# A change to a kernel

A Trainium2 kernel in Tile. Each change is traced through the code before it is run; then its result is given, and at the end why.

## The inputs

From the reference program:

~~~python
kernel_name = 'mk_conv_attn_hybrid_d2_conv_nchw128_9bfef1'
~~~

The reference program's inputs, by name, type and shape:

~~~text
x: float32 [4, 128, 64, 64]
L0_conv_seed_tok_w: float32 [8, 128]
L0_conv_seed_tok_b: float32 [8]
L0_conv_seed_detok_w: float32 [128, 8]
L0_conv_seed_detok_b: float32 [128]
L0_conv_sm_in_w: float32 [66, 8]
L0_conv_sm_in_b: float32 [66]
L0_conv_sm_conv_w: float32 [48, 3]
L0_conv_sm_conv_b: float32 [48]
L0_conv_sm_A_log: float32 [2]
L0_conv_sm_D: float32 [2]
L0_conv_sm_dt_bias: float32 [2]
L0_conv_sm_rms_w: float32 [16]
L0_conv_sm_out_w: float32 [8, 16]
L0_conv_cm_in_w: float32 [2, 196, 16]
L0_conv_cm_in_b: float32 [2, 196]
L0_conv_cm_conv_w: float32 [2, 160, 3]
L0_conv_cm_conv_b: float32 [2, 160]
L0_conv_cm_A_log: float32 [2, 4]
L0_conv_cm_D: float32 [2, 4]
L0_conv_cm_dt_bias: float32 [2, 4]
L0_conv_cm_rms_w: float32 [2, 32]
L0_conv_cm_out_w: float32 [2, 16, 32]
L0_conv_cross_W: float32 [8, 8]
L0_conv_norm1_w: float32 [128]
L0_conv_norm1_b: float32 [128]
L0_conv_norm2_w: float32 [128]
L0_conv_norm2_b: float32 [128]
L0_conv_fc1_w: float32 [256, 128]
L0_conv_fc1_b: float32 [256]
L0_conv_dw_w: float32 [256, 1, 3, 3]
L0_conv_dw_b: float32 [256]
L0_conv_fc2_w: float32 [128, 256]
L0_conv_fc2_b: float32 [128]
L0_conv_skip_scale: float32 [1]
L1_attn_Wq: float32 [128, 128]
L1_attn_bq: float32 [128]
L1_attn_Wk: float32 [128, 128]
L1_attn_bk: float32 [128]
L1_attn_Wv: float32 [128, 128]
L1_attn_bv: float32 [128]
L1_attn_gamma: float32 [128]
L1_attn_beta: float32 [128]
L1_attn_Wo: float32 [128, 128]
L1_attn_bo: float32 [128]
L1_ffn_router_w: float32 [128, 8]
L1_ffn_router_b: float32 [8]
L1_ffn_expert_w: float32 [8, 128, 128]
L1_ffn_expert_b: float32 [8, 128]
~~~

## The kernel

This version passes the check below. Parts that the changes do not touch are left out, as marked.

~~~python
from contextlib import ExitStack
from itertools import islice
import numpy as np
import concourse.bass as bass
import concourse.tile as tile
from concourse import mybir
from concourse.masks import make_identity
F32 = mybir.dt.float32
F32R = mybir.dt.float32r
U32 = mybir.dt.uint32
AF = mybir.ActivationFunctionType
ALU = mybir.AluOpType
AX = mybir.AxisListType
ENG = mybir.EngineType
PSUM = bass.MemoryType.PSUM
NBATCH, C, IMG = 4, 128, 64
L = IMG * IMG
LB = 512
NBLK = L // LB
Q = 64
NT = LB // Q
NU = NT // 2
# ... lines 23 to 28 left out
        self.nh, self.n, self.nl = nh, n, nl
        self.row0, self.rows = row0, rows
        self.ng = nl // 4
        self.np = nl // 2
        self.di = nh * 8
        self.iB, self.iC, self.ix, self.iz, self.idt = 0, 384, 768, 1344, 1536
# ... lines 35 to 39 left out
def pack_mamba(s, in_w, in_b, conv_w, conv_b, A_log, D, dt_bias, rms_w, out_w):
    di, n = s.di, s.n
    W = np.zeros((4, 2, 16, s.nw), np.float32)
# ... lines 43 to 45 left out
    inT = in_w.T
    r = slice(0, s.rows)
    def col(at, n):
        return slice(at, at + n)
    for q in range(2):
        for k in range(3):
            for at, o in ((s.iB, di), (s.iC, di + n)):
                to = col(at + 128 * k + 64 * q, n)
                W[:, q, r, to] = inT[:, di + o:di + o + n]
                taps[:, to] = conv_w[o:o + n, k]
            to = col(s.ix + 192 * k + 64 + 32 * q, di)
            W[:, q, r, to] = inT[:, di:2 * di]
            taps[:, to] = conv_w[:di, k]
# ... lines 59 to 66 stand in the diff
    out = out.reshape(128, -1)
    W = W.reshape(128, -1)
    def put(name, stride, v):
# ... lines 70 to 83 left out
def cat(parts):
    at, where, arrays = 0, {}, []
    for name, a in parts:
        a = np.asarray(a, np.float32).reshape(a.shape[0], -1)
        if a.shape[0] < 128:
            a = np.concatenate([a, np.zeros((128 - a.shape[0], a.shape[1]), np.float32)])
        where[name] = (at, at + a.shape[1])
        arrays.append(a)
        at += a.shape[1]
# ... lines 93 to 102 stand in the diff
    pm = one[:, None, None] & (lane[:, None, None] // 2 == np.arange(4)[:, None]) & (
        head[:, None, None] == np.arange(4)[None, None])
    parts = [
        ("avg", np.full((128, 128), 1.0 / 128)),
        ("ms", (part[:, None] // 32 == part[None] // 32) / 32.0),
        ("mix", (part[:, None] % 16 == np.arange(16)[None])),
        ("two", (part % 32 < 2)[:, None]),
        ("iota", np.tile(np.arange(NEXP), (128, 1))),
        ("reset", np.tile(np.arange(LB) % Q != 0, (128, 1))),
# ... lines 112 to 128 stand in the diff
    def lk(name):
        return np.asarray(a["L0_conv_" + name])
    def at(name):
# ... lines 132 to 134 left out
    const, wc = constants()
# ... lines 136 to 140 left out
    tok = np.zeros((128, 32), np.float32)
# ... lines 142 to 167 left out
class Cols:
    def __init__(self, t, where):
        self.t, self.where = t, where
    def __call__(self, name, rows=None):
        lo, hi = self.where[name]
        return self.t[:, lo:hi] if rows is None else self.t[rows, lo:hi]
class Shared:
    def __init__(self, nc, const, ident, eps, fix):
        self.nc, self.const, self.ident, self.eps = nc, const, ident, eps
        self.xp = []
        for i in range(4):
            xp = fix.tile([128, 2, 8, 48], F32, name=f"xp{i}")
            nc.gpsimd.memset(xp, 0.0)
            self.xp.append(xp)
        self.turn = 0
    def wide(self, name):
        return self.psd.tile([128, 2, LB], F32, tag="d", name=name)
def run(*gens):
    live = [[g, 0, n] for g, n in gens]
    while live:
        e = min(live, key=lambda e: (e[1] + 1) / e[2])
# ... lines 189 to 197 left out
class Mamba:
    def __init__(self, sh, spec, name, w, cols, fix):
        self.sh, self.s, self.name = sh, spec, name
# ... lines 201 to 205 left out
        self.W = sh.wp.tile([128, 2048], F32R, tag="W", name="W_" + name)
        lo = slice(64, 128)
        for at in range(0, s.nw, LB):
# ... lines 209 to 221 left out
        self.bias = {}
# ... lines 223 to 232 left out
    def col(self, name):
        i = MCOLS.index(name)
        return self.cols[:, i:i + 1]
    def reset(self):
        nc, s = self.sh.nc, self.s
        self.first = True
        nc.gpsimd.memset(self.halo, 0.0)
        self.last = self.sh.work.tile([128, s.np * 32], F32, tag="last_" + self.name, name="last0_" + self.name)
        nc.gpsimd.memset(self.last, 0.0)
    def silu(self, out, d, kind, first):
        nc, bs = self.sh.nc, self.bias[kind]
        nc.scalar.activation(out, d, AF.Silu, bias=bs[:, 2:3])
# ... lines 245 to 251 stand in the diff
        ng, npr = s.ng, s.np
        it["turn"] = sh.turn
        sh.turn += 1
        it["first"], self.first = self.first, False
# ... lines 256 to 258 left out
        for k in range(4):
            src = hl[k % 2]
            if s.row0 == 16:
                pieces = [(32 * k, 32, src.rearrange("(p r) l -> r p l", r=32))]
            else:
                q4 = src.rearrange("(p q r) l -> q r p l", q=2, r=32)
# ... lines 265 to 272 stand in the diff
                             start=p == 0, stop=p == npr - 1)
        u = work.tile([128, LB], F32, tag="u", bufs=1, name="u")
        nc.scalar.activation(u, pd, AF.Abs, bias=self.bdt)
        rl = work.tile([128, LB], F32, tag="rl", bufs=1, name="rl")
# ... lines 277 to 309 stand in the diff
                         start=True, stop=True)
# ... lines 311 to 316 stand in the diff
        it["sdT"] = []
        for U in range(NU // 2):
            sdT = work.tile([128, ng, 8, 8], F32, tag="sdT", bufs=4, name="sdT")
            nc.vector.tensor_copy(sdT.rearrange("s g a r -> s a g r"),
                                  pt[:, 2 * U:2 * U + 2, :].rearrange("s u (j r) -> s (u j) r", r=32)[
# ... lines 322 to 328 stand in the diff
        ng, npr, first = s.ng, s.np, it["first"]
        n = 4 * npr
        x4, W = it["x4"], self.w
# ... lines 332 to 334 left out
        xs = big.tile([128, NU, ng, 2 * Q], F32, tag="xs", bufs=1, name="xs")
# ... lines 336 to 357 left out
        for kind, iw, out in (("B", s.iB, Bc), ("C", s.iC, Cc)):
            for i in range(npr // 2):
                d = sh.wide("ps_" + kind)
                for r in range(2):
                    for k in range(3):
                        nc.tensor.matmul(paired(d[:, r, :]), lhsT=W(iw + 128 * k),
                                         rhs=rhs(2 * i + r, k), start=k == 0, stop=k == 2)
                self.silu(out[:, 2 * i:2 * i + 2, :], d, kind, first)
        nc.scalar.preload_act_table_set(LNEXP)
# ... lines 367 to 373 stand in the diff
        for c in range(2):
            nc.scalar.copy(cd[:, c, 0:n], it["cds"][:, 0:n, None, NU * c:NU * c + NU].to_broadcast([128, n, 8, NU]))
        yield
        Bt = Bc.rearrange("p a (t l) -> p a t l", l=Q)
        Ct = Cc.rearrange("p a (t l) -> p a t l", l=Q)
# ... lines 379 to 381 left out
        for U in range(NU // 2):
            sdr = it["sdT"][U]
            bt = sh.wide("pt_b").rearrange("s b (a n) -> s b a n", n=128)[:, :, 0:npr, :]
            for i in range(2):
                for p in range(npr):
                    nc.tensor.transpose(bt[:, i, p, :], pair(Bc[:, p], 2 * U + i), sh.ident)
# ... lines 388 to 393 stand in the diff
                    nc.tensor.transpose(pt[:, g, i, :], xs[:, 2 * U + i, g, :], sh.ident)
            xT = pt.rearrange("s g u (j x) -> s (g u j) x", j=4)
# ... lines 396 to 400 left out
            xds.append(xd)
            xp = sh.xp[2 * (it["turn"] % 2) + U]
            xpf = xp.rearrange("s g a x -> s (g a) x")
            for f in range(2):
                nc.vector.tensor_mul(xpf[:, 0:m, 32 * f:32 * f + 16].rearrange("s a (h d) -> s a h d", d=8),
# ... lines 406 to 412 stand in the diff
                    for g in range(ng):
                        for c in range(2):
                            t = 2 * (2 * U + i) + c
                            for q in range(2):
                                rows = slice(64 * q, 64 * q + 64)
                                nc.tensor.matmul(d[64 * c:64 * c + 64, q, i, jj, g, :],
                                                 lhsT=Bt[rows, 2 * g + jj, t, :], rhs=Ct[rows, 2 * g + jj, t, :],
                                                 start=True, stop=True)
            gm = work.tile([128, 2, 2, 2, ng * Q], F32, tag="gm", bufs=4, name="gm")
            nc.vector.tensor_mul(gm.rearrange("s q u h (g l) -> s q (u h g) l", l=Q),
                                 d.rearrange("s q u h g l -> s q (u h g) l"),
                                 const("tri")[:, None, None, :].to_broadcast([128, 2, 4 * ng, Q]))
            gms.append(gm)
            yield
        it["gm"], it["xp"] = gms, xps
        m = 32 * npr
        S = sh.wide("ps_st").rearrange("p c (x u) -> p c x u", u=NU)[:, :, 0:m, :]
# ... lines 430 to 441 left out
        for c in range(2):
            before = prev.rearrange("p (a d) -> p a d", d=8) if c == 0 else (
                st[:, 0, :, NU - 1].rearrange("p (a d) -> p a d", d=8))
            if c == 1 or not first:
                inj = work.tile([128, 16, 8], F32, tag="inj", bufs=1, name="inj")
                (nc.vector if c else nc.gpsimd).tensor_mul(
                    inj[:, 0:n, :], before, it["cds"][:, 0:n, NT + c:NT + c + 1].to_broadcast([128, n, 8]))
                nc.vector.tensor_add(S[:, c, :, 0], S[:, c, :, 0], inj[:, 0:n, :].rearrange("p a d -> p (a d)"))
            nc.vector.tensor_tensor_scan(
                st[:, c].rearrange("p x u -> p (x u)"), cd[:, c, 0:n].rearrange("p a d u -> p (a d u)"),
                S[:, c].rearrange("p x u -> p (x u)"), 0.0, ALU.mult, ALU.add)
# ... lines 453 to 458 stand in the diff
            for c in range(2):
                for lane in range(s.nl):
                    g, j, p, q = lane // 4, lane % 4, lane // 2, lane % 2
                    rows, t = slice(64 * q, 64 * q + 64), NU * c + u
                    state = prev[rows, 32 * p:32 * p + 32] if t == 0 else (
                        st[rows, (t - 1) // NU, 32 * p:32 * p + 32, (t - 1) % NU])
                    nc.tensor.matmul(dv[32 * j:32 * j + 32, u, g, c, :], lhsT=state, rhs=Ct[rows, p, 2 * u + c, :],
                                     start=True, stop=True)
        y = y.rearrange("p u g x -> p (u g x)")
        nc.vector.tensor_mul(y, d, y)
# ... lines 469 to 518 stand in the diff
                            j = 2 * k + jj
                            for c in range(2):
                                rows = slice(64 * c, 64 * c + 64)
                                nc.tensor.matmul(pyv[32 * j:32 * j + 32, c, :, Q * g:Q * g + Q],
                                                 lhsT=it["xp"][U][rows, g, 4 * i + j, 16 * f:16 * f + 32],
                                                 rhs=e[rows, jj, 2 * f:2 * f + 2, Q * g:Q * g + Q],
                                                 start=f == 0, stop=f == 1)
            for f, name in enumerate(("even", "odd")):
                for c in range(2):
                    nc.vector.scalar_tensor_tensor(y4[:, u, :, c, :], pyv[:, c, f, :].rearrange("p (g l) -> p g l", g=ng),
# ... lines 529 to 552 stand in the diff
        for g in range(ng):
            nc.tensor.matmul(po.rearrange("p (c u l) -> p c u l", c=2, l=Q), lhsT=self.wo[:, g, :], rhs=yg[:, g],
                             start=g == 0, stop=g == ng - 1)
        out(po)
        yield
def rsqrt(nc, out, in_, eps):
    nc.scalar.activation(out, in_, AF.Ln, bias=eps)
    nc.scalar.activation(out, out, AF.Exp, scale=-0.5)
def layer_norm(nc, pool, ps, avg, out, x, eps, tag):
    pm = ps("ps_mean")
    nc.tensor.matmul(pm, lhsT=avg, rhs=x, start=True, stop=True)
    nc.vector.tensor_sub(out, x, pm)
    r = pool.tile([128, LB], F32, tag=tag, name="ln_r")
    nc.scalar.activation(r, out, AF.Square)
    pv = ps("ps_var")
    nc.tensor.matmul(pv, lhsT=avg, rhs=r, start=True, stop=True)
    r = pool.tile([128, LB], F32, tag=tag, name="ln_r")
# ... lines 570 to 572 left out
def group_norm(nc, const, fix, tmp, ps, x, eps):
    mean = fix.tile([128, NBATCH], F32, name="gn_mean")
    var = fix.tile([128, NBATCH], F32, name="gn_var")
    for b in range(NBATCH):
        xb = tmp.tile([128, L], F32, tag="gnx", name="gnx")
        (nc.sync if b % 2 == 0 else nc.scalar).dma_start(out=xb, in_=x[b])
        st = tmp.tile([128, NBLK, 6], F32, tag="bn", name="bn")
        for k in range(NBLK):
            nc.vector.bn_stats(st[:, k, :], xb[:, k * LB:(k + 1) * LB])
        mv = tmp.tile([128, 2], F32, tag="mv", name="mv")
        nc.vector.bn_aggr(mv, st)
        nc.vector.tensor_copy(mean[:, b:b + 1], mv[:, 0:1])
        nc.vector.tensor_copy(var[:, b:b + 1], mv[:, 1:2])
    pm = ps("ps_gm")[:, 0:NBATCH]
    nc.tensor.matmul(pm, lhsT=const("grp"), rhs=mean, start=True, stop=True)
    shift = fix.tile([128, NBATCH], F32, name="gn_shift")
    nc.vector.tensor_copy(shift, pm)
    nc.vector.tensor_sub(mean, mean, shift)
    nc.vector.tensor_mul(mean, mean, mean)
    nc.vector.tensor_add(var, var, mean)
    pv = ps("ps_gv")[:, 0:NBATCH]
    nc.tensor.matmul(pv, lhsT=const("grp"), rhs=var, start=True, stop=True)
    scale = fix.tile([128, NBATCH], F32, name="gn_scale")
    rsqrt(nc, scale, pv, eps)
    nc.vector.scalar_tensor_tensor(shift, shift, -1.0, scale, ALU.mult, ALU.mult)
    return scale, shift
def blk(k):
    return slice(k * LB, (k + 1) * LB)
def layer0(tc, T, td, const, ident, eps, where, batches):
    nc = tc.nc
    with ExitStack() as ctx:
        fix = ctx.enter_context(tc.tile_pool(name="fix0", bufs=1))
        psw = ctx.enter_context(tc.tile_pool(name="psw", bufs=2, space=PSUM))
        dram = ctx.enter_context(tc.tile_pool(name="dram0", bufs=1, space=bass.MemoryType.DRAM))
        def ps(name):
            return psw.tile([128, LB], F32, tag="w", name=name)
        pbt = fix.tile(list(T["pb"].shape), F32, name="pb")
        nc.gpsimd.dma_start(out=pbt, in_=T["pb"])
# ... lines 611 to 620 stand in the diff
        wmix = fix.tile([128, 8, 16], F32, name="wmix")
        with tc.tile_pool(name="mixing", bufs=1) as tmp:
            ws = tmp.tile([128, 8], F32, name="ws")
            m = tmp.tile([128, 1], F32, name="ws_m")
# ... lines 625 to 633 left out
        work = ctx.enter_context(tc.tile_pool(name="work", bufs=2))
        big = ctx.enter_context(tc.tile_pool(name="big", bufs=2))
        sh.work, sh.big, sh.ps = work, big, ps
        sh.wp = ctx.enter_context(tc.tile_pool(name="wp", bufs=2))
        sh.psd = ctx.enter_context(tc.tile_pool(name="psd", bufs=2, space=PSUM))
        sh.psy = ctx.enter_context(tc.tile_pool(name="psy", bufs=1, space=PSUM))
        gfd = dram.tile([128, L], F32, name="gfd")
        def load(b, k):
# ... lines 642 to 655 stand in the diff
                nc.sync.dma_start(out=hl[i], in_=t.bitcast(F32))
            return hl
        mamba = {}
        def branch(name):
            if name not in mamba:
                mamba[name] = Mamba(sh, SEED if name == "seed" else CASC, name, T["w_" + name], T["c_" + name], fix)
# ... lines 662 to 685 stand in the diff
                nc.sync.dma_start(out=gfd[:, blk(self.k)], in_=gf)
            def front(self):
                return self.m.front(self.it)
            def before(self):
                return gfd[:, blk(self.k)]
            def back(self):
                if self.i != 0:
                    self.ys = work.tile([128, LB], F32, tag="ys", name="ys")
                    nc.sync.dma_start(out=self.ys, in_=self.before())
                return self.m.back(self.it, self.done)
# ... lines 696 to 740 stand in the diff
                                               accum_out=sums[b][:, k:k + 1])
                nc.sync.dma_start(out=td[b, :, blk(k)], in_=ys)
        def ffn(b):
            outs, accs = {}, {}
            gmix = work.tile([128, 1], F32, tag="gmix", name="gmix")
            tot = work.tile([128, 1], F32, tag="tot", name="tot")
            nc.vector.tensor_reduce(tot, sums.pop(b), AX.X, ALU.add)
            pg = ps("ps_mix")[:, 0:1]
# ... lines 749 to 776 stand in the diff
                w1 = P("fc1").rearrange("p (g o) -> p g o", g=2)
                accs[k] = []
                for g in range(2):
# ... lines 780 to 782 left out
                    if k == NBLK - 1:
                        nc.gpsimd.memset(h[:, 9, :], 0.0)
# ... lines 785 to 799 stand in the diff
                        tap = h[:, i // 3:i // 3 + 8, i % 3:i % 3 + IMG]
                        w = P("dw")[:, 9 * g + i:9 * g + i + 1]
                        if i == 0:
# ... lines 803 to 822 stand in the diff
                nc.sync.dma_start(out=td[b, :, blk(k)], in_=t)
                yield
            for k in range(NBLK + 2):
                if k < NBLK:
                    yield from merge(k)
                if k > 1:
# ... lines 829 to 836 stand in the diff
            if n < len(every):
                items.append(Cascade(every[n][0], 0, every[n][1]))
# ... lines 839 to 854 stand in the diff
                    run((pending, FFN))
                pending = ffn(items[s - 1].b)
        run((pending, FFN))
def layer1(tc, T, td, const, ident, eps, where, out, batches):
# ... lines 859 to 861 left out
    with ExitStack() as ctx:
        fix = ctx.enter_context(tc.tile_pool(name="fix1", bufs=1))
        kvp = ctx.enter_context(tc.tile_pool(name="kv", bufs=3))
        work = ctx.enter_context(tc.tile_pool(name="work1", bufs=2))
        dram = ctx.enter_context(tc.tile_pool(name="dram1", bufs=2, space=bass.MemoryType.DRAM))
# ... lines 867 to 869 left out
        def ps(name):
            return psm.tile([128, LB], F32, tag="m", name=name)
        pct = fix.tile(list(T["pc"].shape), F32, name="pc")
        nc.scalar.dma_start(out=pct, in_=T["pc"])
        P = Cols(pct, where["pc"])
# ... lines 875 to 879 left out
        nc.vector.tensor_copy(ones2, const("two").to_broadcast([128, 128]))
# ... lines 881 to 886 left out
        ctx.enter_context(tc.manual_schedule(engines={ENG.PE, ENG.DVE, ENG.Pool}))
        qscale = 1.0 / float(np.sqrt(np.float32(HD)))
        qds, kds, vds, cds = {}, {}, {}, {}
        def tmp(tag, name=None, bufs=2, dtype=F32):
# ... lines 891 to 899 left out
            pm = ps("ps_mean")
            nc.tensor.matmul(pm, lhsT=const("avg"), rhs=tk, start=True, stop=True)
# ... lines 902 to 906 left out
            pv = ps("ps_var")
            nc.tensor.matmul(pv, lhsT=const("avg"), rhs=r, start=True, stop=True)
# ... lines 909 to 978 left out
            nc.tensor.matmul(pm, lhsT=const("avg"), rhs=tk, start=True, stop=True)
# ... lines 980 to 985 left out
            nc.tensor.matmul(pv, lhsT=const("avg"), rhs=r, start=True, stop=True)
# ... lines 987 to 1062 left out
        def load(u):
            if u >= len(units):
                return
            b, h, k = units[u]
            if h == 0 and k == 0:
                while ahead or todo:
                    if not ahead:
                        ahead.append(start(todo.pop(0)))
                    advance(ahead)
            k4 = kvp.tile([128, L], F32R, tag="k4", name="k4")
            for j in range(4):
                nc.sync.dma_start(out=k4[32 * j:32 * j + 32, :].bitcast(F32),
                                  in_=kds[b][j // 2, HD * h:HD * h + HD, :])
            q4 = work.tile([128, LB], F32R, tag="q4", bufs=5, name="q4")
            for j in range(4):
                nc.sync.dma_start(out=q4[32 * j:32 * j + 32, :].bitcast(F32),
                                  in_=qds[b][j % 2, HD * h:HD * h + HD, blk(k)])
            V = kvp.tile([128, NQT, HD], F32, tag="V", name="V")
            nc.sync.dma_start(out=V.rearrange("p t d -> p (t d)"), in_=vds[b][h])
            k4s[u], q4s[u], Vs[u] = k4, q4, V
# ... lines 1083 to 1179 left out
        PREP = 10 * NBLK
        todo, live = [], []
# ... lines 1182 to 1191 left out
        pending, sums, budget = None, [], 0.0
# ... lines 1193 to 1229 left out
        for _, task in timed:
            next(task)
        behind += [start(task) for _, task in soon]
        while behind:
            advance(behind)
def emit(tc, T, where, out, batches=range(NBATCH), layers=(0, 1), td=None):
# ... lines 1236 to 1243 stand in the diff
        eps = cp.tile([128, 1], F32, name="eps")
        nc.gpsimd.memset(eps, 1e-5)
        if td is None:
            dram = ctx.enter_context(tc.tile_pool(name="dram", bufs=1, space=bass.MemoryType.DRAM))
            td = dram.tile([NBATCH, C, L], F32, name="td")
# ... lines 1249 to 1256 left out
    arrays, where = pack_inputs(inputs)
    T = {k: nc.dram_tensor(f"in_{k}", v.shape, F32, kind="ExternalInput").ap() for k, v in arrays.items()}
# ... lines 1259 to 1263 left out
~~~

## The check

Each version is built for the chip and then run in the instruction-level simulator with its race detector on. The run must end, and the outputs must be finite and agree with the reference within bounds. A version can fail by a data race, a semaphore race, a deadlock, NaN or inf, wrong values, a read of memory that it has not written, or a refusal by the build. The simulator fills memory that was never written with NaN and refuses most reads of bytes that still belong to an earlier tile. Tile gives a tile its slot at its first write; tiles of one tag take their slots in the order in which the code first writes them, while other ready work may be reordered; a deadlock over slots is found when the kernel is built. The race detector takes semaphore waits and drains, with what follows from them, as order. Queue order serves between TensorE's matmuls and transposes, except in the row-tile case below; on another engine it does not order a compute instruction's write after an earlier compute instruction's read, whatever the distance. It also counts as data races, when nothing orders them, two engines on one PSUM bank and 32-partition quadrant, reads included; two matmuls from different row tiles of one tiling mode into one bank and quadrant; and two Pool instructions in which different Q7 cores both read or both write the same 16 partitions, the cores being counted from each operand's start partition. A wait on an engine's compute instruction covers its earlier compute instructions. Most reads of SBUF or PSUM bytes last written under another tensor's name are refused, padding included.

## Change 1, to the kernel above

~~~diff
--- before.py
+++ after.py
@@ -59,8 +59,9 @@
         W[:, q, r, col(s.iz + 64 + 32 * q, di)] = inT[:, :di]
         for p in range(s.np):
             g, j = (2 * p + q) // 4, (2 * p + q) % 4
-            for role in range(2):
-                W[:, q, r, col(s.idt + 128 * p + 32 * j + 8 * g + 4 * role, s.nh)] = inT[:, 2 * di + 2 * n:]
+            for copy in range(4):
+                to = col(s.idt + 128 * p + 32 * j + 16 * (copy // 2) + 8 * g + 4 * (copy % 2), s.nh)
+                W[:, q, r, to] = inT[:, 2 * di + 2 * n:]
     for lane in range(s.nl):
         g, j = lane // 4, lane % 4
         out[32 * j:32 * j + di, g, s.row0 * lane:s.row0 * lane + s.rows] = out_w.T
@@ -93,10 +94,9 @@
     return np.ascontiguousarray(np.concatenate(arrays, 1)), where
 def constants():
     part = np.arange(128)
-    j, g, role, head = part // 32, part % 32 // 8, part % 8 // 4, part % 4
-    live = g < 2
-    one = live & (role == 0)
-    two = live & (role == 1)
+    j, half, g, role, head = part // 32, part % 32 // 16, part % 16 // 8, part % 8 // 4, part % 4
+    first, second = role == 0, role == 1
+    one = first & (half == 0)
     lane = 4 * g + j
     hp_head = (part % 32) // 8
     heads, groups = np.arange(4)[None], np.arange(2)[None]
@@ -112,17 +112,18 @@
         ("sel", one[:, None] & (lane[:, None] % 2 == part[None] // 64)),
         ("pm", (pm.reshape(128, 16, 1) & (np.arange(NT + 2) % NU != 0)[None, None] | (
             pm.reshape(128, 16, 1) & (np.arange(NT + 2) >= NT)[None, None]))),
-        ("rep0", one[:, None] & (g == 0)[:, None] & (j[:, None] == part[None] // 32) & (head[:, None] == hp_head[None])),
-        ("rep1", one[:, None] & (g == 1)[:, None] & (j[:, None] == part[None] // 32) & (head[:, None] == hp_head[None])),
-        ("ra", one[:, None] & (head[:, None] == heads)),
-        ("rb", two[:, None] & (head[:, None] == heads)),
-        ("la", -1.0 * (two[:, None] & (g[:, None] == groups))),
-        ("lb", one[:, None] & (g[:, None] == groups)),
-        ("s_side", two[:, None]),
+        ("ra", first[:, None] & (head[:, None] == heads)),
+        ("rb", second[:, None] & (head[:, None] == heads)),
+        ("la", -1.0 * (second[:, None] & (g[:, None] == groups))),
+        ("lb", first[:, None] & (g[:, None] == groups)),
+        ("low", -1.0 * (half == 1)[:, None]),
+        ("s_side", second[:, None]),
         ("even", (hp_head % 2 == 0)[:, None]),
         ("odd", (hp_head % 2 == 1)[:, None]),
         ("tri", np.arange(Q)[None] >= part[:, None] % Q),
         ("grp", (part[:, None] // 4 == part[None] // 4) / 4.0),
+        ("rep0", first[:, None] & (g == 0)[:, None] & (j[:, None] == part[None] // 32) & (head[:, None] == hp_head[None])),
+        ("rep1", first[:, None] & (g == 1)[:, None] & (j[:, None] == part[None] // 32) & (head[:, None] == hp_head[None])),
     ]
     return cat(parts)
 def pack_inputs(a):
@@ -245,7 +246,7 @@
         if first:
             for i in range(2):
                 nc.scalar.activation(out[:, :, i:i + 1], d[:, :, i:i + 1], AF.Silu, bias=bs[:, i:i + 1])
-    PREP = 7
+    PREP = 12
     def prep(self, it, hl):
         sh, s, nc = self.sh, self.s, self.sh.nc
         big, work, const = sh.big, sh.work, sh.const
@@ -265,8 +266,9 @@
                 pieces = [(32 * k + 16 * q, 16, q4[q, 0:16]) for q in range(2)]
             for to, n, piece in pieces:
                 nc.sync.dma_start(out=x4[to:to + n, :, 2:].bitcast(F32), in_=piece)
+        yield
+        yield
         nc.gpsimd.tensor_copy(self.halo, x4[:, :, LB:].bitcast(F32))
-        yield
         pd = sh.ps("ps_dt")
         for p in range(npr):
             nc.tensor.matmul(paired(pd), lhsT=self.w(s.idt + 128 * p), rhs=taps(x4, p, 2),
@@ -277,33 +279,40 @@
         nc.scalar.activation(rl, pd, AF.Relu, bias=self.bdt)
         yield
         nc.scalar.activation(u, u, AF.Exp, scale=-1.0)
+        yield
         w1 = work.tile([128, LB], F32, tag="w1", bufs=1, name="w1")
         nc.vector.tensor_scalar(w1, u, 1.0, None, ALU.add)
         yield
         sd = work.tile([128, LB], F32, tag="sd", bufs=1, name="sd")
         nc.scalar.activation(sd, w1, AF.Ln)
         nc.vector.scalar_tensor_tensor(w1, w1, 1.0, u, ALU.subtract, ALU.subtract)
-        nc.gpsimd.tensor_sub(rl, rl, w1)
+        nc.vector.tensor_sub(rl, rl, w1)
         yield
         nc.vector.tensor_add(sd, sd, rl)
         nc.vector.tensor_scalar(rl, sd, self.A, None, ALU.mult)
-        acs = work.tile([128, LB], F32, tag="acs", bufs=3, name="acs")
+        acs = work.tile([128, LB], F32, tag="acs", bufs=1, name="acs")
         nc.vector.tensor_tensor_scan(acs, const("reset"), rl, 0.0, ALU.mult, ALU.add)
-        it["acs"] = acs
         acs3 = acs.rearrange("p (c l) -> p c l", l=Q)
+        yield
+        hi = work.tile([128, LB], F32R, tag="w1", bufs=1, name="ah")
+        nc.scalar.copy(hi, acs)
         u3 = u.rearrange("p (c l) -> p c l", l=Q)
         nc.gpsimd.tensor_sub(u3, acs3[:, :, Q - 1:Q].to_broadcast([128, NT, Q]), acs3)
-        yield
-        nc.scalar.activation(u, u, AF.Exp, scale=const("s_side"))
-        nc.vector.tensor_mul(sd, sd, u)
         cde = work.tile([128, NT + 2], F32, tag="cde", name="cde")
         ends = acs.rearrange("p (u c l) -> p c u l", c=2, l=Q)[:, :, :, Q - 1]
         nc.scalar.activation(cde[:, 0:NT].rearrange("p (c u) -> p c u", c=2), ends, AF.Exp)
         nc.scalar.activation(cde[:, NT:], ends[:, :, 0], AF.Exp)
+        yield
+        a2 = work.tile([128, LB], F32R, tag="a2", bufs=3, name="a2")
+        nc.vector.scalar_tensor_tensor(a2, hi.bitcast(F32), const("low"), acs, ALU.mult, ALU.add)
+        it["a2"] = a2
+        nc.scalar.activation(u, u, AF.Exp, scale=const("s_side"))
         n = 4 * npr
         cdx = work.tile([128, 16, NT + 2], F32, tag="cdx", bufs=1, name="cdx")
         nc.gpsimd.tensor_mul(cdx[:, 0:n, :], cde[:, None, :].to_broadcast([128, n, NT + 2]),
                              const("pm").rearrange("p (a t) -> p a t", a=16)[:, 0:n, :])
+        yield
+        nc.vector.tensor_mul(sd, sd, u)
         yield
         pd = sh.ps("ps_cd")[:, 0:n * (NT + 2)]
         nc.tensor.matmul(pd, lhsT=const("sel"), rhs=cdx[:, 0:n, :].rearrange("p a b -> p (a b)"),
@@ -311,6 +320,7 @@
         cds = work.tile([128, 16, NT + 2], F32, tag="cds", name="cds")
         nc.vector.tensor_copy(cds[:, 0:n, :].rearrange("p a t -> p (a t)"), pd)
         it["cds"] = cds
+        yield
         pt = sh.ps("pt_sd").rearrange("s (u r) -> s u r", r=128)
         for u in range(NU):
             nc.tensor.transpose(pt[:, u, :], sd[:, 2 * u * Q:2 * (u + 1) * Q], sh.ident)
@@ -322,7 +332,7 @@
                                       :, :, 0:8 * ng].rearrange("s a (g r) -> s a g r", r=8))
             it["sdT"].append(sdT.rearrange("s g a r -> s (g a) r"))
         yield
-    FRONT = 8
+    FRONT = 10
     def front(self, it):
         sh, s, nc = self.sh, self.s, self.sh.nc
         big, work, const = sh.big, sh.work, sh.const
@@ -367,7 +377,7 @@
         yield
         d = sh.wide("ps_ea")
         for g in range(ng):
-            nc.tensor.matmul(d[:, g, :], lhsT=const(f"rep{g}"), rhs=it["acs"], start=True, stop=True)
+            nc.tensor.matmul(d[:, g, :], lhsT=sh.rep[g], rhs=it["a2"], start=True, stop=True)
         y = big.tile([128, NU, ng, 2 * Q], F32, tag="y", bufs=2, name="y")
         nc.scalar.activation(by_tile(y), d[:, 0:ng, :].rearrange("p g (u x) -> p g u x", u=NU), AF.Exp)
         cd = work.tile([128, 2, 16, 8, NU], F32, tag="cd", bufs=1, name="cd")
@@ -388,6 +398,7 @@
             bT = work.tile([128, 2, npr, 128], F32, tag="bT", name="bT")
             nc.scalar.copy(bT, bt)
             bTs.append(bT)
+            yield
             pt = sh.ps("pt_x").rearrange("s (g u x) -> s g u x", g=2, u=2)[:, 0:ng]
             for i in range(2):
                 for g in range(ng):
@@ -406,7 +417,6 @@
                                      xT[:, :, 16 * f:16 * f + 16].rearrange("s a (h d) -> s a h d", d=8),
                                      sdr[:, :, 2 * f:2 * f + 2, None].to_broadcast([128, m, 2, 8]))
             xps.append(xp)
-            yield
             d = sh.wide("ps_g")[:, :, 0:256 * ng].rearrange("s q (u h g l) -> s q u h g l", u=2, h=2, g=ng)
             for i in range(2):
                 for jj in range(2):
@@ -453,6 +463,8 @@
         self.last = work.tile([128, s.np * 32], F32, tag="last_" + self.name, name="last_" + self.name)
         nc.gpsimd.tensor_copy(self.last[:, :, None], st[:, 1, :, NU - 1:NU])
         yield
+        self.sides(it, 0)
+        yield
         d = sh.wide("ps_yo").rearrange("p b x -> p (b x)")[:, 0:NT * ng * Q]
         dv = d.rearrange("p (u g c l) -> p u g c l", u=NU, g=ng, c=2)
         for u in range(NU):
@@ -469,50 +481,54 @@
         nc.vector.scalar_tensor_tensor(y, xs.rearrange("p u g x -> p (u g x)"), self.col("D"), y, ALU.mult, ALU.add)
         it["y"], it["zs"] = y, zs.rearrange("p u g x -> p (u g x)")
         yield
-    BACK = 13
+    def sides(self, it, U):
+        sh, ng, nc = self.sh, self.s.ng, self.sh.nc
+        a3 = it["a2"].bitcast(F32).rearrange("p (u c l) -> p u c l", c=2, l=Q)[:, 2 * U:2 * U + 2]
+        rt = sh.work.tile([128, 4, 2, 2, Q], F32R, tag="rt", bufs=1, name="rt")
+        for h in range(4):
+            nc.scalar.activation(rt[:, h], a3, AF.Identity, bias=sh.const("rb")[:, h:h + 1],
+                                 scale=sh.const("ra")[:, h:h + 1])
+        lt = sh.work.tile([128, ng, 2, 2, Q], F32R, tag="lt", bufs=1, name="lt")
+        for g in range(ng):
+            nc.scalar.activation(lt[:, g], a3, AF.Identity, bias=sh.const("lb")[:, g:g + 1],
+                                 scale=sh.const("la")[:, g:g + 1])
+        it["sides"] = rt, lt
+    BACK = 12
     def back(self, it, out):
         sh, s, nc = self.sh, self.s, self.sh.nc
         work, const, ng = sh.work, sh.const, s.ng
-        acs3 = it["acs"].rearrange("p (u c l) -> p u c l", c=2, l=Q)
         y, zs = it["y"], it["zs"]
         y4 = y.rearrange("p (u g c l) -> p u g c l", u=NU, g=ng, c=2)
-        es, rl = {}, {}
+        es = {}
         def exponentials(u):
-            U, i = divmod(u, 2)
-            if i == 0:
-                a3 = acs3[:, u:u + 2]
-                rt = work.tile([128, 4, 2, 2, Q], F32, tag="rt", bufs=1, name="rt")
-                for h in range(4):
-                    nc.vector.tensor_scalar(rt[:, h], a3, const("ra")[:, h:h + 1], const("rb")[:, h:h + 1],
-                                            ALU.mult, ALU.add)
-                lt = work.tile([128, ng, 2, 2, Q], F32, tag="lt", bufs=1, name="lt")
+            i = u % 2
+            rt, lt = it["sides"]
+            ds = [sh.wide("ps_d") for _ in range(2)]
+            for j2 in range(2):
                 for g in range(ng):
-                    nc.vector.tensor_scalar(lt[:, g], a3, const("la")[:, g:g + 1], const("lb")[:, g:g + 1],
-                                            ALU.mult, ALU.add)
-                rl[U] = rt, lt
-            rt, lt = rl[U]
-            ds = [sh.wide("ps_d") for _ in range(2)]
-            for g in range(ng):
-                for j in range(4):
-                    rows = slice(32 * j, 32 * j + 32)
-                    dv = ds[j // 2][:, j % 2, 0:256 * ng].rearrange("s (h g l) -> s h g l", h=4, g=ng)
-                    for c in range(2):
-                        nc.tensor.matmul(dv[64 * c:64 * c + 64, :, g, :], lhsT=lt[rows, g, i, c, :],
-                                         rhs=rt[rows, :, i, c, :], start=True, stop=True)
+                    for j in (2 * j2, 2 * j2 + 1):
+                        rows = slice(32 * j, 32 * j + 32)
+                        dv = ds[j2][:, j % 2, 0:256 * ng].rearrange("s (h g l) -> s h g l", h=4, g=ng)
+                        for c in range(2):
+                            nc.tensor.matmul(dv[64 * c:64 * c + 64, :, g, :], lhsT=lt[rows, g, i, c, :],
+                                             rhs=rt[rows, :, i, c, :], start=True, stop=True)
             es[u] = []
             for k in range(2):
                 e = work.tile([128, 2, 4, ng * Q], F32, tag="e", bufs=E_BUFS, name="e")
                 nc.scalar.activation(e.rearrange("s j h x -> s j (h x)"), ds[k][:, :, 0:256 * ng], AF.Exp)
                 es[u].append(e)
+        def weigh(u):
+            U, i = divmod(u, 2)
+            for k, e in enumerate(es[u]):
+                for jj in range(2):
+                    nc.vector.scalar_tensor_tensor(
+                        e[:, jj], e[:, jj], 1.0,
+                        it["gm"][U][:, jj, i, k:k + 1, :].to_broadcast([128, 4, ng * Q]), ALU.min, ALU.mult)
         def within(u):
             U, i = divmod(u, 2)
             py = sh.psy.tile([128, 2, LB], F32, tag="y", name="py")
             pyv = py[:, :, 0:128 * ng].rearrange("p c (h x) -> p c h x", h=2)
             for k, e in enumerate(es.pop(u)):
-                for jj in range(2):
-                    nc.vector.scalar_tensor_tensor(
-                        e[:, jj], e[:, jj], 1.0,
-                        it["gm"][U][:, jj, i, k:k + 1, :].to_broadcast([128, 4, ng * Q]), ALU.min, ALU.mult)
                 for g in range(ng):
                     for f in range(2):
                         for jj in range(2):
@@ -529,24 +545,31 @@
                                                    const(name), y4[:, u, :, c, :], ALU.mult, ALU.add)
         exponentials(0)
         yield
+        exponentials(1)
+        weigh(0)
+        self.sides(it, 1)
+        yield
         for u in range(NU):
+            within(u)
             if u + 1 < NU:
-                exponentials(u + 1)
-                yield
-            within(u)
+                weigh(u + 1)
+            if u + 2 < NU:
+                exponentials(u + 2)
             yield
         n = NT * ng * Q
         nc.gpsimd.tensor_mul(zs, y, zs)
         yield
         nc.scalar.activation(y, zs, AF.Square)
+        yield
         d = sh.wide("ps_ms").rearrange("p b x -> p (b x)")[:, 0:n]
         for i in range(ng):
             nc.tensor.matmul(d[:, i * LB:(i + 1) * LB], lhsT=const("ms"), rhs=y[:, i * LB:(i + 1) * LB],
                              start=True, stop=True)
-        yield
         nc.scalar.activation(y, d, AF.Ln, bias=sh.eps, scale=4.0 / s.nh)
         nc.scalar.activation(y, y, AF.Exp, scale=-0.5)
+        yield
         nc.vector.scalar_tensor_tensor(y, zs, self.col("rms"), y, ALU.mult, ALU.mult)
+        yield
         yield
         yg = y.rearrange("p (u g c l) -> p g c u l", u=NU, g=ng, c=2)
         po = sh.ps("ps_out")
@@ -611,10 +634,13 @@
         P = Cols(pbt, where["pb"])
         sh = Shared(nc, const, ident, eps, fix)
         with tc.tile_pool(name="gn", bufs=2) as tmp:
-            lo, hi = where["const"]["grp"]
-            grp = tmp.tile([128, 128], F32, name="grp")
-            nc.gpsimd.dma_start(out=grp, in_=T["const"][:, lo:hi])
-            scale, shift = group_norm(nc, lambda name: grp, fix, tmp, ps, T["x"], eps)
+            lo = where["const"]["grp"][0]
+            more = tmp.tile([128, 384], F32, name="more")
+            nc.gpsimd.dma_start(out=more, in_=T["const"][:, lo:lo + 384])
+            scale, shift = group_norm(nc, lambda name: more[:, 0:128], fix, tmp, ps, T["x"], eps)
+            rep = fix.tile([128, 256], F32R, name="rep")
+            nc.vector.tensor_copy(rep, more[:, 128:384])
+            sh.rep = [rep[:, 0:128], rep[:, 128:256]]
         h1 = [fix.tile([128, 10, 66], F32, name=f"h1_{i}") for i in range(2)]
         for t in h1:
             nc.gpsimd.memset(t, 0.0)
@@ -642,14 +668,14 @@
             xin = work.tile([128, LB], F32, tag="xg", bufs=3, name="xin")
             nc.sync.dma_start(out=xin, in_=T["x"][b, :, blk(k)])
             return xin
-        def normed(b, k):
-            xg = load(b, k)
-            nc.vector.tensor_scalar(xg, xg, scale[:, b:b + 1], shift[:, b:b + 1], ALU.mult, ALU.add)
-            return xg
-        def halves(x):
-            hl = dram.tile([2, 128, LB], F32, tag="hl", bufs=8, name="hl")
+        def normed(b, xg):
+            nc.scalar.activation(xg, xg, AF.Identity, bias=shift[:, b:b + 1], scale=scale[:, b:b + 1])
+        def high(x):
             hi = work.tile([128, LB], F32R, tag="hi", bufs=1, name="hi")
             nc.scalar.copy(hi, x)
+            return hi
+        def low(x, hi):
+            hl = dram.tile([2, 128, LB], F32, tag="hl", bufs=8, name="hl")
             lo = work.tile([128, LB], F32R, tag="lo", bufs=1, name="lo")
             nc.vector.tensor_sub(lo, x, hi.bitcast(F32))
             for i, t in enumerate((hi, lo)):
@@ -662,24 +688,30 @@
             return mamba[name]
         class Seed:
             def __init__(self, k):
-                self.k, self.i, self.last = k, None, False
-            def prep(self):
-                k, it = self.k, {}
-                self.it = it
-                self.m = branch("seed")
-                if k == 0:
-                    self.m.reset()
+                self.k, self.i, self.last, self.name = k, None, False, "seed"
+            def outer(self):
+                k = self.k
+                xs = [load(b, k) for b in range(2)]
+                yield
                 pg = ps("ps_tok")
                 for b in range(NBATCH):
-                    nc.tensor.matmul(pg[32 * b:32 * b + 32, :], lhsT=P("tok"), rhs=normed(b, k),
-                                     start=True, stop=True)
+                    normed(b, xs[b])
+                    nc.tensor.matmul(pg[32 * b:32 * b + 32, :], lhsT=P("tok"), rhs=xs[b], start=True, stop=True)
+                    if b < 2:
+                        xs.append(load(b + 2, k))
                 g = work.tile([128, LB], F32, tag="xg", bufs=3, name="g")
                 nc.vector.tensor_scalar(g, pg, P("tokb"), None, ALU.add)
                 nc.sync.dma_start(out=gfd[:, blk(k)], in_=g)
                 yield
-                hl = halves(g)
-                yield
-                yield from self.m.prep(it, hl)
+                hi = high(g)
+                yield
+                self.hl = low(g, hi)
+                yield
+            def prep(self):
+                self.m, self.it = branch(self.name), {}
+                if self.k == 0:
+                    self.m.reset()
+                return self.m.prep(self.it, self.hl)
             def done(self, po):
                 gf = self.ys
                 nc.vector.tensor_add(gf, po, gf)
@@ -696,45 +728,48 @@
         sums, mids = {}, {}
         class Cascade(Seed):
             def __init__(self, b, i, k):
-                self.b, self.i, self.k = b, i, k
+                self.b, self.i, self.k, self.name = b, i, k, f"casc{i}"
                 self.last = i == 1 and k == NBLK - 1
+            def outer(self):
+                b, k = self.b, self.k
+                if self.i == 1:
+                    return
+                xg = load(b, k)
+                yield
+                normed(b, xg)
+                yield
+                pm = ps("ps_mean")
+                nc.tensor.matmul(pm, lhsT=const("avg"), rhs=xg, start=True, stop=True)
+                nc.vector.tensor_sub(xg, xg, pm)
+                yield
+                r = work.tile([128, LB], F32, tag="sq", name="ln_r")
+                nc.scalar.activation(r, xg, AF.Square)
+                yield
+                pv = ps("ps_var")
+                nc.tensor.matmul(pv, lhsT=const("avg"), rhs=r, start=True, stop=True)
+                rsqrt(nc, r, pv, eps)
+                yield
+                nc.vector.tensor_mul(xg, xg, r)
+                nc.vector.tensor_scalar(xg, xg, P("n1w"), P("n1b"), ALU.mult, ALU.add)
+                nc.sync.dma_start(out=td[b, :, blk(k)], in_=xg)
+                yield
+                hi = high(xg)
+                yield
+                self.hl = low(xg, hi)
+                yield
             def prep(self):
                 b, i, k = self.b, self.i, self.k
-                self.it = {}
-                self.m = branch(f"casc{i}")
-                if k == 0:
-                    self.m.reset()
                 if i == 1:
+                    self.hl = mids.pop((b, k))
                     if k == 0:
                         sums[b] = work.tile([128, NBLK], F32, tag="sums", name="sums")
-                    hl = mids.pop((b, k))
-                    yield from self.m.prep(self.it, hl)
-                    return
-                xg = normed(b, k)
-                pm = ps("ps_mean")
-                nc.tensor.matmul(pm, lhsT=const("avg"), rhs=xg, start=True, stop=True)
-                xn = xg
-                nc.vector.tensor_sub(xn, xg, pm)
-                yield
-                r = work.tile([128, LB], F32, tag="sq", name="ln_r")
-                nc.scalar.activation(r, xn, AF.Square)
-                pv = ps("ps_var")
-                nc.tensor.matmul(pv, lhsT=const("avg"), rhs=r, start=True, stop=True)
-                yield
-                rsqrt(nc, r, pv, eps)
-                nc.vector.tensor_mul(xn, xn, r)
-                nc.vector.tensor_scalar(xn, xn, P("n1w"), P("n1b"), ALU.mult, ALU.add)
-                nc.sync.dma_start(out=td[b, :, blk(k)], in_=xn)
-                yield
-                hl = halves(xn)
-                yield
-                yield from self.m.prep(self.it, hl)
+                return super().prep()
             def before(self):
                 return td[self.b, :, blk(self.k)]
             def done(self, po):
                 b, k = self.b, self.k
                 if self.i == 0:
-                    mids[b, k] = halves(po)
+                    mids[b, k] = low(po, high(po))
                     return
                 ys = self.ys
                 nc.vector.scalar_tensor_tensor(ys, ys, P("skip"), po, ALU.mult, ALU.add,
@@ -749,28 +784,34 @@
             nc.tensor.matmul(pg, lhsT=wmix.rearrange("p a b -> p (a b)"), rhs=tot, start=True, stop=True)
             nc.vector.tensor_scalar(gmix, pg, 1.0 / L, None, ALU.mult)
             yield
+            pm = ps("ps_gmix")[:, 0:1]
+            nc.tensor.matmul(pm, lhsT=const("avg"), rhs=gmix, start=True, stop=True)
+            nc.vector.tensor_sub(gmix, gmix, pm)
             def merge(k):
                 y = work.tile([128, LB], F32, tag="outs", bufs=3, name="outs")
                 outs[k] = y
                 nc.sync.dma_start(out=y, in_=td[b, :, blk(k)])
-                nc.vector.tensor_scalar(y, y, gmix, None, ALU.add)
+                yield
+                yield
                 pm = ps("ps_mean")
                 nc.tensor.matmul(pm, lhsT=const("avg"), rhs=y, start=True, stop=True)
-                nc.vector.tensor_sub(y, y, pm)
+                nc.vector.scalar_tensor_tensor(y, y, gmix, pm, ALU.add, ALU.subtract)
                 yield
                 r = work.tile([128, LB], F32, tag="sq", name="ln_r")
                 nc.scalar.activation(r, y, AF.Square)
+                gf = work.tile([128, LB], F32, tag="ys", name="gf8")[0:8, :]
+                nc.sync.dma_start(out=gf, in_=gfd[32 * b:32 * b + 8, blk(k)])
+                xg = load(b, k)
+                yield
                 pv = ps("ps_var")
                 nc.tensor.matmul(pv, lhsT=const("avg"), rhs=r, start=True, stop=True)
-                gf = work.tile([128, LB], F32, tag="gf8", bufs=1, name="gf8")[0:8, :]
-                nc.sync.dma_start(out=gf, in_=gfd[32 * b:32 * b + 8, blk(k)])
-                yield
                 rsqrt(nc, r, pv, eps)
+                yield
                 nc.vector.tensor_mul(y, y, r)
+                normed(b, xg)
                 pd = ps("ps_det")
                 nc.tensor.matmul(pd, lhsT=P("detok", slice(0, 8)), rhs=gf, start=True, stop=True)
                 nc.vector.scalar_tensor_tensor(y, y, P("n2w"), pd, ALU.mult, ALU.add)
-                xg = normed(b, k)
                 nc.vector.scalar_tensor_tensor(y, y, bias2, xg, ALU.add, ALU.add)
                 yield
             def conv(k):
@@ -785,15 +826,16 @@
                     b1 = P("fc1_b")[:, g:g + 1]
                     ph = ps("ps_h")
                     nc.tensor.matmul(ph, lhsT=w1[:, g, :], rhs=outs[k], start=True, stop=True)
-                    nc.vector.tensor_scalar(h[:, 1:9, 1:65], ph.rearrange("p (r w) -> p r w", w=IMG),
-                                            b1, None, ALU.add)
+                    nc.scalar.activation(h[:, 1:9, 1:65], ph.rearrange("p (r w) -> p r w", w=IMG), AF.Identity, bias=b1)
+                    ph = ps("ps_hh")
                     for row, src, at in ((0, k - 1, LB - IMG), (9, k + 1, 0)):
                         if not 0 <= src < NBLK:
                             continue
-                        ph = ps("ps_hh")[:, 0:IMG]
-                        nc.tensor.matmul(ph, lhsT=w1[:, g, :], rhs=outs[src][:, at:at + IMG],
+                        to = IMG * (row // 9)
+                        nc.tensor.matmul(ph[:, to:to + IMG], lhsT=w1[:, g, :], rhs=outs[src][:, at:at + IMG],
                                          start=True, stop=True)
-                        nc.vector.tensor_scalar(h[:, row, 1:65], ph, b1, None, ALU.add)
+                        nc.scalar.activation(h[:, row, 1:65], ph[:, to:to + IMG], AF.Identity, bias=b1)
+                    yield
                     acc = work.tile([128, LB], F32, tag="acc", name="acc")
                     a3 = acc.rearrange("p (r w) -> p r w", w=IMG)
                     for i in range(9):
@@ -803,20 +845,20 @@
                             nc.vector.tensor_scalar(a3, tap, w, P("dw_b")[:, g:g + 1], ALU.mult, ALU.add)
                         else:
                             nc.vector.scalar_tensor_tensor(a3, tap, w, a3, ALU.mult, ALU.add)
-                        if i == 4:
+                        if i % 3 == 2:
                             yield
                     accs[k].append(acc)
-                    yield
             def close(k):
                 acc = accs.pop(k)
                 for a in acc:
                     nc.scalar.activation(a, a, AF.Gelu_apprx_tanh)
                 nc.scalar.preload_act_table_set(LNEXP)
+                xin = load(b, k)
+                yield
                 pf = ps("ps_f")
                 for g in range(2):
                     nc.tensor.matmul(pf, lhsT=P("fc2")[:, 128 * g:128 * g + 128], rhs=acc[g],
                                      start=g == 0, stop=g == 1)
-                xin = load(b, k)
                 t = work.tile([128, LB], F32, tag="ys", name="t")
                 nc.vector.scalar_tensor_tensor(t, pf, P("fc2_b"), outs[k], ALU.add, ALU.add)
                 nc.gpsimd.tensor_add(t, t, xin)
@@ -829,8 +871,8 @@
                     yield from close(k - 2)
                 if 0 < k <= NBLK:
                     yield from conv(k - 1)
-        FFN = 1 + 8 * NBLK
-        ctx.enter_context(tc.manual_schedule(engines={ENG.Activation}))
+        FFN = 1 + 16 * NBLK
+        ctx.enter_context(tc.manual_schedule(engines={ENG.Activation, ENG.PE, ENG.DVE, ENG.Pool}))
         items = [Seed(k) for k in range(NBLK)]
         every = [(b, k) for b in batches for k in range(NBLK)]
         for n in range(len(every) + 2):
@@ -839,16 +881,18 @@
             if n > 1:
                 items.append(Cascade(every[n - 2][0], 1, every[n - 2][1]))
         pending = None
-        for s in range(-1, len(items) + 1):
+        for s in range(-2, len(items) + 1):
             gens = []
             if 0 < s:
                 gens.append((items[s - 1].back(), Mamba.BACK))
             if 0 <= s < len(items):
                 gens.append((items[s].front(), Mamba.FRONT))
-            if s + 1 < len(items):
-                gens.append((items[s + 1].prep(), Mamba.PREP + 4))
+            if 0 <= s + 1 < len(items):
+                gens.append((items[s + 1].prep(), Mamba.PREP))
+            if s + 2 < len(items):
+                gens.append((items[s + 2].outer(), 8))
             if pending is not None:
-                gens.append((islice(pending, 5), 5))
+                gens.append((islice(pending, 9), 9))
             run(*gens)
             if 0 < s and items[s - 1].last:
                 if pending is not None:
@@ -1236,8 +1280,8 @@
     nc = tc.nc
     with ExitStack() as ctx:
         cp = ctx.enter_context(tc.tile_pool(name="const", bufs=1))
-        ct = cp.tile(list(T["const"].shape), F32, name="const_sb")
-        nc.gpsimd.dma_start(out=ct, in_=T["const"])
+        ct = cp.tile([128, where["const"]["grp"][0]], F32, name="const_sb")
+        nc.gpsimd.dma_start(out=ct, in_=T["const"][:, 0:where["const"]["grp"][0]])
         const = Cols(ct, where["const"])
         ident = cp.tile([128, 128], F32, name="ident")
         make_identity(nc, ident)
~~~

### Trace

1. Hunks in order.
 - `pack_mamba`: dt columns written four times (`copy`) at 16*(copy//2)+8g+4*(copy%2).
 - `constants`: `half`, `first`, `second`, `low`; `rep0`/`rep1` move after `grp`.
 - `PREP` 12, `prep`: more yields; `acs` to one slot; `hi` on tag `w1`; new `a2` (F32R, 3 slots).
 - `FRONT` 10, `front`: `sh.rep[g]` times `it["a2"]`; a moved yield; a call of `sides(it, 0)`.
 - `sides`, `BACK` 12, `back`: `rt`/`lt` on ScalarE (1 slot each), `weigh` split from `within`.
 - `layer0`: `more`, `rep`; `halves` split into `high` (tag `hi`, 1 slot) and `low` (tag `lo`, 1 slot).
 - `Seed`/`Cascade`: new `outer` generators; `mids` filled by `low(po, high(po))`.
 - `ffn`: `gmix` centred, `gf8` on tag `ys`, two halo rows in one PSUM tile, more yields.
 - Schedule: `manual_schedule` gains PE, DVE and Pool; `s` starts at -2; `outer` is run for item s+2.
 - `emit`: `ct` ends where `grp` begins.

2. dt rows. Width is `s.nh`, at most 4, so offsets 0, 4, 8, 12 and 16 to 28 do not overlap inside a 32-row group. `sd` is transposed and sliced `0:8*ng`, at most 16 rows, which are the half-0 rows 8g+4*role+head as before. Whether `A` and `bdt` also fill rows 16 to 31 depends on the packing lines left out. No verdict rests on that.

3. Split arithmetic. `a2 = hi*low + acs`, with `low` 0 on half 0 and -1 on half 1, gives the rounded value and its remainder. `rep` uses `first` on both halves, so the matmul adds both parts. `rt` holds a on `first` and 1 on `second`; `lt` holds 1 on `first` and -a on `second`; the sum is a(l)-a(s). `sel` and `pm` keep `one`, half 0 only, so no double count arises there.

4. Constants. `grp`, `rep0` and `rep1` are the last 384 columns, and `more` loads `lo:lo + 384`. `rep` is written by `nc.vector.tensor_copy(rep, more[:, 128:384])` before any `front`. `low` lies before `grp`, inside `ct`. Closed.

5. Space. `acs`/`a2` go from 3 to 4 slots of 2 KiB (+2), `gf8` leaves (-2), `ct` loses 1.5 KiB and `rep` adds 1 KiB. There is no growth.

6. Do `rt`/`lt`, with one slot, meet the next item? `back` reads the second pair last in `exponentials(3)`, its piece 4 (4/12). `front` of the following item writes its pair at 8/10. Inside `back`, `exponentials(0)` and `(1)` come before `self.sides(it, 1)`. Every release precedes the next first write in code order. Closed. `a2` has three slots for items s-1, s and s+1, and `sides(it, 1)` ends each use within its `back`. Closed.

7. `xg`, three slots: one cascade `xg` through `outer`, plus one of FFN's `xg` or `xin`, which follow each other. That makes two live. `Seed.outer` loads its third and fourth only after matmuls 0 and 1 and writes `g` after all four. Closed. `ys`, two slots: the `back` tile, plus `gf` or `t` of FFN. Closed.

8. FFN count: `merge` 6 pieces, `close` 2, `conv` 8, so 16 per block. `FFN = 1 + 16 * NBLK` matches.

9. `hi`, one slot. Formerly `halves` made the copy and the subtraction in one stretch without a yield. Now `outer` does `hi = high(xg)`, `yield`, `self.hl = low(xg, hi)`. The other user is `mids[b, k] = low(po, high(po))` in `done`. Can `done` run inside that yield?
 - `run` takes the smallest `(e[1] + 1) / e[2]`, and `min` keeps the first of equals.
 - `Cascade.outer` pieces: load 1, normed 2, mean 3, square 4, variance 5, scale and store 6, `high` 7, `low` 8. With n = 8, `high` is at 0.875 and `low` at 1.0.
 - `back` pieces: 1, 2, the four `u` trips 3 to 6, `zs` 7, Square 8, `ms` 9, `rms` 10, empty 11, `out(po)` 12. With n = 12, piece 11 is at 0.917 and piece 12 at 1.0.
 - `gens` appends `back` first and `outer` after `prep`, so at the tie `back` piece 12 runs first. Code order is outer `high`, then `done`, then outer `low`.

10. Does one run pair two users with i = 0? `back` takes `items[s - 1]` and `outer` takes `items[s + 2]`, three apart. Seeds are items 0 to 7. Then 8 is C0(0), 9 is C0(1), 10 is C0(2), 11 is C1(0), 12 is C0(3), 13 is C1(1), 14 is C0(4).
 - 8 with 11: `outer` of i = 1 returns at once. 10 with 13: the same.
 - 11 with 14: `done` of i = 1 does not use `hi`. A middle pair such as 20 with 23 has a C1 in `outer`; the tail has only C1.
 - 9 with 12: both are i = 0. This is run s = 10, with back of C0(1) and outer of C0(3). Seed backs do not call `high` at all.
 So exactly one run collides.

11. Trace of s = 10. ScalarE: `nc.scalar.copy(hi, x)` for C0(3) fills the only `hi` slot. Then `done` of C0(1) emits another `nc.scalar.copy(hi, x)`, whose tile needs that slot. The slot is freed only after C0(3)'s `nc.vector.tensor_sub(lo, x, hi.bitcast(F32))` and the DMA from `hi`.
 - On VectorE the code order is `done`'s `tensor_sub(lo, po, hi)` first, then C0(3)'s `tensor_sub`.
 - The first needs the second `hi` copy; that copy needs the slot; the slot needs the later subtraction.
 - Could the later subtraction be moved up? `manual_schedule(engines={ENG.Activation, ENG.PE, ENG.DVE, ENG.Pool})` puts VectorE in code order for this loop, so it stays behind.
 - Could a second slot serve? `tag="hi", bufs=1` says no.
 The cycle is closed and does not depend on timing.

12. Remaining places. The halo rows in `ps_hh` use disjoint columns 0:64 and 64:128, each with `start=True`. The second clears written-bits of the bank but no data, as the Trainium skill's PSUM page states, and neither group accumulates further. `gmix` minus its mean, with `pm` subtracted, equals the old centring. Both hold.

13. Weighing. The certain fault is the slot cycle on `hi` in run s = 10, from the tie at 1.0 with `back` first. It is a build-time matter and so precedes any value or race. The unseen packing of `A` is only possible. The forecast is a deadlock over the `hi` slot, found when the kernel is built.

Verdict before the run: it deadlocks (chance of passing: 5 in 100).

### Result

The version deadlocked.

~~~text
DeadlockException: Deadlock detected!
Tile ys_9110 (needed by I-9111, InstDMACopy from kernel.py::726) is waiting for a slot of tag 'ys' (without tag= or offset=, a tile's tag is its name) of pool 'work' (bufs=2); all of that tag's slots are held by ys_6448, ys_7779.
Tile xin_9197 (needed by I-9198, InstDMACopy from kernel.py::669) is waiting for a slot of tag 'xg' of pool 'work' (bufs=3); all of that tag's slots are held by xin_5192, xin_6535, xin_7866.
Tile hi_5764 (needed by I-5765, InstTensorCopy from kernel.py::675) is waiting for a slot of tag 'hi' (without tag= or offset=, a tile's tag is its name) of pool 'work' (bufs=1); all of that tag's slots are held by hi_5688.
Tile ps_z_5817 (needed by I-5818, InstMatmult from kernel.py::353) is waiting for a slot of tag 'd' of pool 'psd' (bufs=2); all of that tag's slots are held by ps_d_5785, ps_d_5786.
If the tiles on a line above must be live at the same time, raise bufs= for their tag or give some of them another tag.
  line 1304, in kernel: with tile.TileContext(nc) as tc:
~~~

## Why change 1 failed

Another version passed the same check. Against the failing version (the hunks that bear on the fault; 5 others are left out):

~~~diff
--- before.py
+++ after.py
@@ -703,9 +706,7 @@
                 nc.vector.tensor_scalar(g, pg, P("tokb"), None, ALU.add)
                 nc.sync.dma_start(out=gfd[:, blk(k)], in_=g)
                 yield
-                hi = high(g)
-                yield
-                self.hl = low(g, hi)
+                self.hl = low(g, high(g))
                 yield
             def prep(self):
                 self.m, self.it = branch(self.name), {}
@@ -753,9 +754,7 @@
                 nc.vector.tensor_scalar(xg, xg, P("n1w"), P("n1b"), ALU.mult, ALU.add)
                 nc.sync.dma_start(out=td[b, :, blk(k)], in_=xg)
                 yield
-                hi = high(xg)
-                yield
-                self.hl = low(xg, hi)
+                self.hl = low(xg, high(xg))
                 yield
             def prep(self):
                 b, i, k = self.b, self.i, self.k
@@ -890,7 +889,7 @@
             if 0 <= s + 1 < len(items):
                 gens.append((items[s + 1].prep(), Mamba.PREP))
             if s + 2 < len(items):
-                gens.append((items[s + 2].outer(), 8))
+                gens.append((items[s + 2].outer(), 7))
             if pending is not None:
                 gens.append((islice(pending, 9), 9))
             run(*gens)
~~~

The rule comes from the code and the message: tag `hi` has `bufs=1`, and slots go in code order. In `Cascade.outer` the change puts a `yield` between `hi = high(xg)` and `self.hl = low(xg, hi)`.

In run s = 10, `outer` serves C0(3) (item 12) and `back` serves C0(1) (item 9). With 8 pieces, `high` runs at 7/8; with 12, `out(po)` runs at 12/12, ahead of `low` at 8/8 because `back` is first in `gens`. So `mids[b, k] = low(po, high(po))` falls inside the gap. Its copy needs the slot that C0(3)'s copy holds. That slot is not freed before C0(3)'s `tensor_sub`, which `manual_schedule` keeps on VectorE behind `done`'s `tensor_sub`, which needs the second copy. The cycle closes.

The message shows `hi_5764` waiting for `hi_5688`; likely these two, since it does not name their callers. The `ps_z`, `xin` and `ys` waits are likely consequences.

Earlier, `halves` had no yield between copy and subtraction, and VectorE was not in the manual schedule. The repair writes `self.hl = low(xg, high(xg))`, and the same in `Seed.outer`, and declares 7 pieces. No other user can enter between, so this cures the cycle.

On a chip. The build stops while the instructions are being ordered, so no program exists and nothing reaches a chip.

The trace in hindsight. Steps 9 to 11 decided it: the tie at 1.0, the single pair 9 with 12, and the cycle through VectorE. The recount agrees: 12 `back` pieces, 8 `outer` pieces, 16 FFN pieces per block, and one colliding run.

Step 5 is false in "There is no growth". The lasting change is +2 -2 -1.5 +1 = -0.5 KiB, but pool `gn` has `bufs=2` and `more` has 384 columns in place of 128, so it grows by 2 KiB. That pool closes before `work` opens.

Step 2 left `A` and `bdt` open on left-out lines; the deadlock does not settle that. Step 9 relies on `run`, whose body is partly left out; the message fits that reading.

To carry over. When a yield is put between the fill and the last read of a one-slot tile, list every other generator that fills that tag, and order their pieces by `run`'s fractions, ties included. With the reading engine in code order, a second fill together with its read in the gap is a deadlock.
